# A change to a kernel

A Trainium2 kernel in raw Bass. Each change is traced through the code before it is run; then its result is given, and at the end why.

## The inputs

From the reference program:

~~~python
kernel_name = 'mk_conv_seq_d1_conv_nchw64_c0af1e'
_drawn_inputs = setup_inputs
def setup_inputs(seed: int = 0):
    np.random.seed(seed)
    _w = jnp.asarray
    def _rec_inputs():
        import jax
        import jax.numpy as jnp
        _gk = jax.random.key(seed)
        x = -0.000125 + 0.9999 * jax.random.normal(jax.random.fold_in(_gk, 1), (2, 64, 512, 512), jnp.float32)
        return x
    x = _rec_inputs()
    def _L0_conv_setup():
        import jax, jax.numpy as jnp
        import numpy as np
        from jax import lax
        _REC_LO = np.array([0.23037781330885523, 0.7148465705525415, 0.6308807679295904, -0.02798376941698385, -0.18703481171888114, 0.030841381835986965, 0.032883011666982945, -0.010597401784997278], dtype=np.float32)
        _DEC_LO = _REC_LO[::-1].copy()
        _DEC_HI = (_REC_LO * np.array([-1.0, 1.0] * 4, dtype=np.float32)).copy()
        _FLEN = 8
        _K = 0.1
        _LN_EPS = 1e-05
        def _dwt_last(x):
            pad = [(0, 0)] * (x.ndim - 1) + [(_FLEN - 1, _FLEN - 1)]
            xe = jnp.pad(x, pad, mode='symmetric')[..., 1:]
            L = xe.shape[-1]
            lhs = xe.reshape(-1, 1, L)
            rhs = jnp.stack([jnp.asarray(_DEC_LO[::-1]), jnp.asarray(_DEC_HI[::-1])])[:, None, :]
            y = lax.conv_general_dilated(lhs, rhs, window_strides=(2,), padding='VALID')
            y = y.reshape(x.shape[:-1] + (2, y.shape[-1]))
            return (y[..., 0, :], y[..., 1, :])
        def _dwt_axis(x, axis):
            x = jnp.swapaxes(x, axis, -1)
            a, d = _dwt_last(x)
            return (jnp.swapaxes(a, axis, -1), jnp.swapaxes(d, axis, -1))
        key = jax.random.key(seed)
        k1, k2, k3 = jax.random.split(key, 3)
        B, C, H, W = (2, 64, 512, 512)
        x = jax.random.normal(k1, (B, C, H, W), dtype=jnp.float32)
        conv_w = jax.random.normal(k2, (C, C), dtype=jnp.float32) * (1.0 / np.sqrt(C))
        conv_b = jax.random.normal(k3, (C,), dtype=jnp.float32) * 0.01
        ln_w = jnp.ones((C,), dtype=jnp.float32)
        ln_b = jnp.zeros((C,), dtype=jnp.float32)
        return {'x': x, 'conv_w': conv_w, 'conv_b': conv_b, 'ln_w': ln_w, 'ln_b': ln_b}
    _L0_conv_all = _L0_conv_setup()
    _L0_conv_in = {k: v for k, v in _L0_conv_all.items() if k in ('conv_w', 'conv_b', 'ln_w', 'ln_b', )}
    del _L0_conv_all
    return {
        "x": x,
        "L0_conv_conv_w": _L0_conv_in["conv_w"],
        "L0_conv_conv_b": _L0_conv_in["conv_b"],
        "L0_conv_ln_w": _L0_conv_in["ln_w"],
        "L0_conv_ln_b": _L0_conv_in["ln_b"],
    }
def setup_inputs(seed=0):
    import zlib
    import numpy as np
    out = dict(_drawn_inputs(seed))
    spreads = {'L0_conv_ln_w': (1.0, 0.2), 'L0_conv_ln_b': (0.0, 0.1)}
    factors = {'L0_conv_conv_b': 5.937}
    for name, (base, spread) in spreads.items():
        noise = np.random.default_rng([zlib.crc32(name.encode()), seed]).standard_normal(out[name].shape)
        drawn = base * np.exp(spread * noise) if base else spread * noise
        out[name] = jnp.asarray(drawn.astype(out[name].dtype))
    for name, factor in factors.items():
        out[name] = (out[name] * factor).astype(out[name].dtype)
    return out
~~~

## The kernel

This version passes the check below. Parts that the changes do not touch are left out, as marked.

~~~python
from contextlib import ExitStack
import concourse.bass as bass
from concourse import mybir
import numpy as np
F32 = mybir.dt.float32
F32R = mybir.dt.float32r
ALU = mybir.AluOpType
ACT = mybir.ActivationFunctionType
AX = mybir.AxisListType
B, C, H, W = 2, 64, 512, 512
P = 128
NIMG = B * C
TAPS = 8
# ... lines 14 to 26 stand in the diff
PAIRS = L + 1
RG = 4
TPS = B * RG
STEPS = PAIRS // RG
TRIPS = STEPS // 2
# ... lines 32 to 38 stand in the diff
    lo = np.array([0.23037781330885523, 0.7148465705525415, 0.6308807679295904, -0.02798376941698385,
                   -0.18703481171888114, 0.030841381835986965, 0.032883011666982945,
                   -0.010597401784997278], dtype=np.float32)
    hi = (lo * np.array([-1.0, 1.0] * 4, dtype=np.float32))[::-1]
    full = np.zeros((2, L, H), np.float32)
    for f, taps in enumerate((lo, hi)):
        for n in range(L):
            for k in range(TAPS):
                i = 2 * n - (TAPS - 2) + k
                i = -1 - i if i < 0 else 2 * H - 1 - i if i >= H else i
                full[f, n, i] += taps[k]
# ... lines 50 to 56 stand in the diff
    f = s - i
    return i, (0.0 if i < 0 else 1.0 if i + 1 >= L else 1.0 - f), (1.0 if i < 0 else 0.0 if i + 1 >= L else f)
def column_upsampler():
    up = np.zeros((MB, W), np.float32)
    for (w0, n), low in zip(SEG, SEGLOW):
        for w in range(w0, w0 + n):
            i, a, b = lerp(w)
            for k, v in ((i, a), (i + 1, b)):
                if v:
                    up[k - low, w] = v
    return up
def first_row(pair):
    return (8097 * pair - 2000) // 4096
def row_weights():
    f = np.zeros((2, C, PAIRS, 2), np.float32)
    seen = np.zeros(H, int)
    for pair in range(PAIRS):
        for g in range(2):
            h = tile_row(pair) + g
            i, a, b = lerp(h)
            if i + 1 == pair:
                seen[h] += 1
                f[0, :, pair, g], f[1, :, pair, g] = -a, -b
    assert (seen == 1).all()
    return f.reshape(P, 2 * PAIRS)
def tile_row(pair):
    return 0 if pair == 0 else H - 2 if pair == PAIRS - 1 else first_row(pair)
def selectors():
    p = np.arange(P)
    mean = np.zeros((P, TPS // VB, P // VB), np.float32)
    spread = np.zeros((P, TPS, P), np.float32)
    for v in range(TPS // VB):
        for at in (0, LOW):
            mean[p, v, at + 2 * v + p // C] = 1.0 / C
    for t in range(TPS):
        for at in (0, LOW):
# ... lines 93 to 100 stand in the diff
    with ExitStack() as ctx:
        def sb(name, shape, dt=F32):
            return ctx.enter_context(nc.sbuf_tensor(name, shape, dt))
# ... lines 104 to 109 stand in the diff
        mean_sel = sb("mean_sel", [P, TPS // VB, P // VB])
        spread_sel = sb("spread_sel", [P, TPS, P], F32R)
        minus_low = sb("minus_low", [P, 1])
        gate_one = sb("gate_one", [P, 1])
        ln_eps = sb("ln_eps", [P, 1])
        zero_row = sb("zero_row", [P, L])
        w_t = sb("w_t", [P, C])
        w_sum = sb("w_sum", [P, 1])
        w_cent = sb("w_cent", [P, C])
        b_rows = sb("b_rows", [P, C])
        b_sum = sb("b_sum", [P, 1])
        b_col = sb("b_col", [P, 1])
        b_cent = sb("b_cent", [P, 1])
# ... lines 123 to 133 stand in the diff
        q_lo = sb("q_lo", [MB, 2, 3, P], F32R)
        y_sq = sb("y_sq", [P, 2 * VB, W])
        y = sb("y", [P, 2, TPS, W])
        z = sb("z", [P, 2, TPS, W])
        def part(tensor, rows, at, shape):
            dims = [chr(ord("a") + i) for i in range(len(tensor.shape) - 1)]
            flat = tensor[:].rearrange(f"p {' '.join(dims)} -> p ({' '.join(dims)})")
            n = int(np.prod(shape))
            to = [chr(ord("a") + i) for i in range(len(shape))]
            ap = flat[0:rows, at:at + n].rearrange(f"p ({' '.join(to)}) -> p {' '.join(to)}",
# ... lines 144 to 156 stand in the diff
        vr = sb("vr", [P, W])
        vrr = sb("vrr", [P, W])
        rstd = sb("rstd", [P, W])
        r_hi = sb("r_hi", [P, W], F32R)
# ... lines 161 to 166 stand in the diff
        dve_chain = sem("dve_chain")
# ... lines 168 to 181 stand in the diff
        resid_done = sem("resid_done")
        scaled_done = sem("scaled_done")
        m_done = sem("m_done")
# ... lines 185 to 204 left out
        norm_done = sem("norm_done")
        relu_done = [sem(f"relu_done{b}") for b in range(B)]
# ... lines 207 to 217 stand in the diff
            return banks[:, 2 + t % 4, :]
        v_bank = banks[:, 6, :]
        def z_tile(k):
            return z[:, k // TPS % 2, k % TPS, :]
        bc_bank = banks[:, 7, :]
        @block.sync
        def _(sp):
            def load_image(i, u):
# ... lines 226 to 231 stand in the diff
            sp.dma_start(w_t[:], bass.AP(conv_wt.tensor, 0, [[0, 2], [C, C], [1, C]])).then_inc(const_in, 16)
            for col, src in ((b_col, conv_b), (lnw_col, ln_w), (lnb_col, ln_b)):
                sp.dma_start(col[:], bass.AP(src.tensor, 0, [[0, 2], [1, C], [1, 1]])).then_inc(const_in, 16)
            sp.dma_start(b_rows[:], bass.AP(conv_b.tensor, 0, [[0, P], [1, C]])).then_inc(const_in, 16)
            sp.wait_ge(cleared, 1)
# ... lines 237 to 248 stand in the diff
                    load_image(2 * p + u, u)
                    if store:
                        store_m(p - M_LAG, u)
            for p in range(1, M_LAG):
                images(p, store=False)
            with sp.Fori(M_LAG, NIMG // 2) as p:
                images(p)
            def load_x(step, u, t):
                b, r = t // RG, t % RG
                pair = RG * step + r
                low = tile_row(pair) if isinstance(step, int) else first_row(pair)
                if not (isinstance(step, int) and step < 2):
                    sp.wait_ge(y_done, TPS * step - 2 * TPS + t + 1)
                sp.dma_start(x_rows[r % 2 * C:(r % 2 + 1) * C, u, b, r // 2],
                             x[b, :, bass.ds(low, 2), :]).then_inc(xr_landed[u][b], 16)
            def load_m(step, u, b):
                if not (isinstance(step, int) and step < 2):
                    sp.wait_ge(q_done, TPS * step - 2 * TPS + RG * b + RG)
                for s in range(2):
                    src = m_dram[b * C:(b + 1) * C, bass.ds(RG * step + s, RG), :]
                    sp.dma_start(m_rows[s * C:(s + 1) * C, u, b], src).then_inc(mr_landed[u][b], 16)
            for t in range(RG):
# ... lines 271 to 292 stand in the diff
                for t in range(TPS):
                    if t % RG == 0:
                        load_m(n, u, t // RG)
                    load_x(n, u, t)
            for n in range(2, 6):
                step(n, n % 2)
# ... lines 299 to 307 stand in the diff
            def store_row(g, b, step, r, u):
                pair = RG * step + r
                low = tile_row(pair) if isinstance(pair, int) else first_row(pair)
                t = RG * b + r % RG
                pool.dma_start(out[b, :, bass.ds(low + g, 1), :].rearrange("c h w -> c (h w)"),
                               z[g * C:(g + 1) * C, u if r >= 0 else 1 - u, t, :]
                               ).then_inc(z_stored[g][b][r % 2], 16)
            def store_z(step, u, j):
                b, r = j % B, j // B
                if not (isinstance(step, int) and step == 0 and r == 0):
# ... lines 318 to 322 left out
            def step(n, u):
                for j in range(TPS):
                    store_z(n, u, j)
            step(0, 0)
            step(1, 1)
            with pool.Fori(1, TRIPS) as p:
# ... lines 329 to 331 left out
            for b in range(B):
                for i in range(2):
                    pool.wait_ge(z_stored[0][b][i], 16 * ((PAIRS - i) // 2))
# ... lines 335 to 382 stand in the diff
                if r == 0:
# ... lines 384 to 386 left out
                if not (isinstance(p, int) and p == 0 and k < 2):
                    pe.wait_ge(q_copied, 2 * TPS * p + k - 1)
                for s in range(3):
                    last = nc.tensor.matmul(q_bank(k)[:, s, :], m_rows[:, u, b, r, SEGLOW[s]:SEGLOW[s] + MB],
                                            w_rows[:, u, 2 * r:2 * r + 2, :].rearrange("p g c -> p (g c)"),
                                            start=True, stop=True)
                last.then_inc(q_done, 1)
            def conv_x_ready(p, k):
# ... lines 395 to 397 left out
                if not (isinstance(p, int) and p == 0 and k < 4):
                    pe.wait_ge(y_copied, 2 * TPS * p + k - 2)
            def conv_x(k):
                u, b, r = k // TPS, k % TPS // RG, k % RG
                for g in range(2):
                    for t in range(2):
                        rows = slice(t * C, (t + 1) * C)
                        nc.tensor.matmul(y_bank(k + t)[g * C:(g + 1) * C, :], w_cent[rows, :],
                                         x_rows[rows, u, b, r // 2, g, :],
                                         start=True, stop=False, skip_group_check=True)
            def up(p, k):
                o = y_bank(k)
                pe.wait_ge(q_copied, 2 * TPS * p + k + 1)
                for s, (w0, n) in enumerate(SEG):
                    for part in (q_hi, q_lo):
                        last = nc.tensor.matmul(o[:, w0:w0 + n], part[:, k % 2, s, :], up_w[:, w0:w0 + n],
                                                start=False, stop=(s == 2 and part is q_lo), skip_group_check=True)
                last.then_inc(y_done, 1)
            def variances(p, k):
# ... lines 417 to 420 left out
                for t in range(VB):
                    rows = slice(P // VB * t, P // VB * (t + 1))
                    last = nc.tensor.matmul(v_bank[rows, :], mean_sel[:, v, :], y_sq[:, (k + t) % (2 * VB), :],
                                            start=(v == 0), stop=(v == TPS // VB - 1))
                last.then_inc(v_done, 1)
            def spread(p, k, first=False):
# ... lines 427 to 429 left out
                if not (first and k < 1):
# ... lines 431 to 433 left out
            def trip(p, first=False, last=False):
                tiles = TPS if last else 2 * TPS
                for k in range(tiles):
                    if k % VB == 2 and not (first and k == 2):
# ... lines 438 to 440 left out
                    if not (last and k == tiles - 1):
# ... lines 442 to 444 left out
                    if not (first and k < LAG):
# ... lines 446 to 454 stand in the diff
                trip(p)
            trip(TRIPS, last=True)
# ... lines 457 to 459 left out
        @block.scalar
# ... lines 461 to 519 stand in the diff
                    act.wait_ge(y_done, 2 * TPS * p + k - 1)
                nc.scalar.copy(q_hi[:, k % 2], q_bank(k)).then_inc(qhi_done, 1)
            def square_y(p, k):
                act.wait_ge(y_done, 2 * TPS * p + k + 1)
                if k % VB == 0 and not (isinstance(p, int) and p == 0 and k < 2 * VB):
                    act.wait_ge(v_done, 2 * TPS // VB * p + k // VB - 1)
                nc.scalar.activation(y_sq[:, k % (2 * VB), :], y_bank(k), ACT.Square, bias=b_cent[:]
                                     ).then_inc(ysq_done, 1)
                if not (isinstance(p, int) and p == 0):
                    act.wait_ge(norm_done, 2 * TPS * p + k - 2 * TPS + 1)
                nc.scalar.activation(y[:, k // TPS, k % TPS, :], y_bank(k), ACT.Identity, scale=lnw_col[:],
                                     bias=b_scaled[:]).then_inc(y_copied, 1)
            def first_rsqrt(n, u, first):
                act.wait_ge(v_done, TPS // VB * n + TPS // VB)
                if not first:
                    act.wait_ge(rstd_done, n)
                nc.scalar.activation(lvar[:], v_bank, ACT.Ln, bias=ln_eps[:]).then_inc(lvar_done, 1)
                act.wait_ge(lvar_done, n + 1)
                nc.scalar.activation(r_try[:], lvar[:], ACT.Exp, scale=-0.5).then_inc(rtry_done, 1)
            def trip(p, first=False, last=False):
                tiles = TPS if last else 2 * TPS
                for k in range(tiles):
                    if not (last and k == tiles - 1):
                        copy_q(p, k + 1)
                    if k % TPS == 2 and not (first and k == 2):
                        first_rsqrt(2 * p + k // TPS - 1, 1 - k // TPS, first)
                    if k >= 1:
                        square_y(p, k - 1)
                    elif not first:
# ... lines 549 to 551 left out
            trip(0, first=True)
            with act.Fori(1, TRIPS) as p:
                trip(p)
            trip(TRIPS, last=True)
# ... lines 556 to 558 left out
        def _(dve):
# ... lines 560 to 585 stand in the diff
                    dve.wait_ge(rec_done, n)
                    nc.vector.scalar_tensor_tensor(resid[:], energy, GATE_ONE, rec[:, u],
# ... lines 588 to 621 stand in the diff
            nc.vector.reduce_sum(w_sum[:], w_t[:], AX.X)
            nc.vector.reduce_sum(b_sum[:], b_rows[:], AX.X).then_inc(dve_chain, 1)
            dve.wait_ge(dve_chain, 1)
            nc.vector.scalar_tensor_tensor(w_cent[:], w_sum[:].to_broadcast([P, C]), -1.0 / C, w_t[:],
                                           ALU.mult, ALU.add)
            nc.vector.scalar_tensor_tensor(b_cent[:], b_sum[:], -1.0 / C, b_col[:], ALU.mult, ALU.add
                                           ).then_inc(dve_chain, 1)
            dve.wait_ge(dve_chain, 2)
# ... lines 630 to 648 stand in the diff
                f = rows_f[:, bass.ds((2 * p + u) * WCOLS, WCOLS)]
                nc.vector.tensor_tensor(w_rows[:, u], f.unsqueeze(2).to_broadcast([P, WCOLS, C]),
                                        w_cent[:].unsqueeze(1).to_broadcast([P, WCOLS, C]),
                                        ALU.mult).then_inc(wr_done, 1)
            def relu(p, k):
                dve.wait_ge(norm_done, 2 * TPS * p + k + 1)
                zt = z_tile(k)
                nc.vector.tensor_scalar(zt, zt, lnb_col[:], 0.0, ALU.add, ALU.max
                                        ).then_inc(relu_done[k % TPS // RG], 16)
            def split_q(p, k):
                dve.wait_ge(qhi_done, 2 * TPS * p + k + 1)
                if not (isinstance(p, int) and p == 0 and k < 2):
# ... lines 661 to 663 left out
            def read_variance(n, u, first):
                dve.wait_ge(lvar_done, n + 1)
                if not first:
                    dve.wait_ge(vr_done, n)
                nc.vector.tensor_scalar(var[:], v_bank, LN_EPS, None, ALU.add).then_inc(var_done, 1)
            def newton(n, part):
                if part == 0:
                    dve.wait_ge(rtry_done, n + 1)
                    dve.wait_ge(var_done, n + 1)
                    nc.vector.tensor_tensor(vr[:], var[:], r_try[:], ALU.mult).then_inc(vr_done, 1)
                if part == 1:
                    dve.wait_ge(vr_done, n + 1)
                    nc.vector.scalar_tensor_tensor(vrr[:], vr[:], -0.5, r_try[:],
                                                   ALU.mult, ALU.mult).then_inc(vrr_done, 1)
                if part == 2:
                    dve.wait_ge(vrr_done, n + 1)
                    nc.vector.scalar_tensor_tensor(rstd[:], vrr[:], 1.5, r_try[:],
                                                   ALU.add, ALU.mult).then_inc(rstd_done, 1)
            def split_r(n, u, part):
# ... lines 683 to 687 left out
                if part == 1:
# ... lines 689 to 691 left out
                    nc.vector.scalar_tensor_tensor(r_parts[:, u, :], r_hi[:].bitcast(F32), minus_low[:], rstd[:],
                                                   ALU.mult, ALU.add).then_inc(r_done, 1)
            def normalise(p, k):
# ... lines 695 to 702 left out
                nc.vector.tensor_tensor(z_tile(k), bc_bank, y[:, k2 // TPS, k2 % TPS, :], ALU.mult).then_inc(norm_done, 1)
            def trip(p, first=False, last=False):
                tiles = TPS if last else 2 * TPS
                for k in range(tiles):
                    u, at = k // TPS, k % TPS
# ... lines 708 to 734 left out
            trip(0, first=True)
            trip(1)
            with dve.Fori(2, TRIPS) as p:
                trip(p)
            trip(TRIPS, last=True)
            read_variance(STEPS - 1, 0, False)
            for part in range(3):
                newton(STEPS - 1, part)
            for part in range(2):
                split_r(STEPS - 1, 0, part)
# ... lines 745 to 748 left out
_OUTS = [((B, C, H, W), 'float32')]
def kernel(**inputs):
# ... lines 751 to 755 left out
    arrays, args = {}, []
# ... lines 757 to 763 stand in the diff
        arrays[f"in_{name}_dram"] = a
# ... lines 765 to 768 left out
    build(nc, *args)
# ... lines 770 to 772 left out
~~~

## The check

Each version is built for the chip and then run in the instruction-level simulator with its race detector on. The run must end, and the outputs must be finite and agree with the reference within bounds. A version can fail by a data race, a semaphore race, a deadlock, NaN or inf, wrong values, a read of memory that it has not written, or a refusal by the build. The simulator fills memory that was never written with NaN and refuses most reads of bytes that still belong to an earlier tile. The race detector takes semaphore waits and drains, with what follows from them, as order. Queue order serves between TensorE's matmuls and transposes, except in the row-tile case below; on another engine it does not order a compute instruction's write after an earlier compute instruction's read, whatever the distance. It also counts as data races, when nothing orders them, two engines on one PSUM bank and 32-partition quadrant, reads included; two matmuls from different row tiles of one tiling mode into one bank and quadrant; and two Pool instructions in which different Q7 cores both read or both write the same 16 partitions, the cores being counted from each operand's start partition. A wait on an engine's compute instruction covers its earlier compute instructions. Most reads of SBUF or PSUM bytes last written under another tensor's name are refused, padding included.

## Change 1, to the kernel above

~~~diff
--- before.py
+++ after.py
@@ -14,13 +14,21 @@
 L = (H + TAPS - 1) // 2
 NB = H // P
 BW = P // 2 + 3
+HB = 64
+QW = HB // 2 + 3
 HALF = P + 3
-LAP = 2 * HALF - L
+MAIN = 2 * P
+TAIL = L - MAIN
+TIMG = 16
+TROWS = 6
+TP = TROWS * TIMG
+TGROUP = 64
+NTAIL = NIMG // TGROUP
+LAGS = 9
 K_GATE = 0.1
 LN_EPS = 1e-5
 GATE_ONE = 1.0 + 1e-8 / K_GATE ** 2
 MB = 88
-MSTART = [0, MB, 2 * HALF - MB]
 MPAD = L + 2
 SEG = [(0, 172), (172, 170), (342, 170)]
 SEGLOW = [0, 86, L - MB]
@@ -32,7 +40,7 @@
 WCOLS = 2 * RG
 VB = 4
 LOW = P // VB // 2
-M_LAG = 3
+M_LAG = 2
 Z_LAG = 5
 LAG = TPS + 6
 def filter_bands():
@@ -50,7 +58,11 @@
     bands = np.zeros((P, NB, 2, BW), np.float32)
     for q in range(NB):
         bands[:, q] = full[:, q * BW - 3 * q:q * BW - 3 * q + BW, q * P:(q + 1) * P].transpose(2, 0, 1)
-    return bands
+    sums = np.stack((bands, bands * np.array([1.0, -1.0], np.float32)[:, None]), axis=3)
+    tail = np.zeros((TROWS, TIMG, 2, TAIL, TIMG), np.float32)
+    for i in range(TIMG):
+        tail[:, i, :, :, i] = full[:, MAIN:, H - TROWS:].transpose(2, 0, 1)
+    return bands, sums, tail.reshape(TP, 2 * TAIL * TIMG)
 def lerp(n):
     s = (n + 0.5) * L / H - 0.5
     i = int(np.floor(s))
@@ -93,8 +105,9 @@
             spread[at + P // VB * (t % VB) + 2 * (t // VB) + p // C, t, p] = 1.0
     minus_low = -(p % (P // VB) >= LOW).astype(np.float32)[:, None]
     return mean, spread, minus_low
-def build(nc, x, conv_wt, conv_b, ln_w, ln_b, c_bands, c_up, c_rows, c_mean, c_spread, c_low, out):
+def build(nc, x, conv_wt, conv_b, ln_w, ln_b, c_bands, c_sums, c_tail, c_up, c_rows, c_mean, c_spread, c_low, out):
     m_dram = nc.dram_tensor("m_scratch", (NIMG, MPAD, L), F32, kind="Internal").ap()
+    x_tail = x.rearrange("b (k j i) h w -> i (b k j) h w", i=TIMG, j=TGROUP // TIMG)
     x_img = x.rearrange("b c (q p) w -> (b c) p q w", p=P)
     x_rows_of = x.rearrange("b c h w -> b h c w")
     out_rows_of = out.rearrange("b c h w -> b h c w")
@@ -104,6 +117,8 @@
         def sem(name):
             return ctx.enter_context(nc.semaphore(name))
         bands = sb("bands", [P, NB, 2, BW])
+        sums = sb("sums", [P, NB, 2, 2, BW])
+        tail_band = sb("tail_band", [TP, 2 * TAIL * TIMG])
         up_in = sb("up_in", [MB, W])
         up_w = sb("up_w", [MB, W], F32R)
         rows_f = sb("rows_f", [P, 2 * PAIRS])
@@ -123,11 +138,11 @@
         b_scaled = sb("b_scaled", [P, 1])
         lnw_col = sb("lnw_col", [P, 1])
         lnb_col = sb("lnb_col", [P, 1])
-        rec = sb("rec", [MB, 2, 3, L])
-        resid = sb("resid", [MB, 3, L])
-        scaled = sb("scaled", [MB, 3, L])
+        rec = sb("rec", [P, 2, 4, HALF])
+        resid = sb("resid", [P, 4, HALF])
+        scaled = sb("scaled", [P, 2, 2, HALF])
         x_rows = sb("x_rows", [P, 2, B, RG // 2, 2, W])
-        m_out = sb("m_out", [MB, 2, 3, L])
+        m_out = sb("m_out", [P, 2, 2, L])
         m_rows = sb("m_rows", [P, 2, B, RG, L])
         w_rows = sb("w_rows", [P, 2, WCOLS, C])
         q_hi = sb("q_hi", [MB, 2, 3, P], F32R)
@@ -144,13 +159,13 @@
                                                    **dict(zip(to[:-1], shape[:-1])))
             return ap, at + n
         x_in, _ = part(y, P, 0, (2, NB, W))
-        hfilt, _ = part(x_rows, P, 2 * TPS * W - 2 * NB * 2 * 2 * HALF, (2, NB, 2, 2 * HALF))
+        hfilt, _ = part(x_rows, P, 2 * TPS * W - 2 * NB * 2 * MAIN, (2, NB, 2, MAIN))
         spread_in, _ = part(x_rows, P, 0, (TPS, P))
-        sq, _ = part(y_sq, MB, 0, (3, 2, L))
-        uv, at = part(z, MB, 0, (2, 3, 2, L))
-        det, at = part(z, MB, at, (2, 3, L))
-        energy, at = part(z, MB, at, (3, L))
-        logd, _ = part(z, MB, at, (3, L))
+        sq, _ = part(y_sq, P, 0, (2, 2, 2, HALF))
+        sd, at = part(z, P, 0, (2, 2, 2, 2, HALF))
+        energy, at = part(z, P, at, (4, HALF))
+        logd, at = part(z, P, at, (4, HALF))
+        x_last, _ = part(z, TP, at, (NIMG // TIMG, W))
         var = sb("var", [P, W])
         lvar = sb("lvar", [P, W])
         r_try = sb("r_try", [P, W])
@@ -161,6 +176,7 @@
         r_parts = sb("r_parts", [P, 2, W], F32R)
         banks = ctx.enter_context(nc.psum_tensor("banks", [P, 8, 512], F32))
         bands_in = sem("bands_in")
+        sums_in = sem("sums_in")
         const_in = sem("const_in")
         cleared = sem("cleared")
         pads_out = sem("pads_out")
@@ -168,14 +184,17 @@
         ready = sem("ready")
         x_landed = [sem(f"x_landed{i}") for i in range(2)]
         m_stored = [sem(f"m_stored{i}") for i in range(2)]
+        tail_in = sem("tail_in")
+        tail_stored = sem("tail_stored")
+        first_done = sem("first_done")
+        upper_done = [sem(f"upper_done{j}") for j in range(4)]
+        unit_open = sem("unit_open")
         h_done = sem("h_done")
-        h_act = sem("h_act")
-        h_dve = sem("h_dve")
+        h_copied = [sem(f"h_copied{q}") for q in range(NB)]
+        w_done = sem("w_done")
+        sd_done = [sem(f"sd_done{k}") for k in range(2)]
         folded = sem("folded")
-        w_done = sem("w_done")
-        uv_done = sem("uv_done")
         sq_done = sem("sq_done")
-        det_done = sem("det_done")
         energy_done = sem("energy_done")
         log_done = sem("log_done")
         rec_done = sem("rec_done")
@@ -207,11 +226,12 @@
         NCONST = 10
         WREADY = 1
         block = ctx.enter_context(nc.Block())
-        def h_bank(col_block):
-            pair = banks[:, 2 * (col_block % 2):2 * (col_block % 2) + 2, 0:2 * HALF]
-            return pair.rearrange("p h (f n) -> p h f n", f=2)
-        def w_bank(row_block):
-            return banks[0:MB, 4 + 2 * (row_block % 2):6 + 2 * (row_block % 2), 0:L]
+        def h_bank(q):
+            return banks[:, q, :].rearrange("p (f n) -> p f n", f=2)
+        def w_bank(v):
+            return banks[:, 4 + v, 0:2 * HALF].rearrange("p (s n) -> p s n", s=2)
+        def w_banks(blk):
+            return banks[:, 4 + 2 * blk:6 + 2 * blk, 0:2 * HALF].rearrange("p h (s n) -> p h s n", s=2)
         def q_bank(t):
             return banks[0:MB, t % 2, 0:3 * P].rearrange("p (s m) -> p s m", s=3)
         def y_bank(t):
@@ -226,6 +246,7 @@
                 sp.dma_start(x_in[:, u], x_img[i]).then_inc(x_landed[u], 16)
             sp.dma_start(bands[:], c_bands).then_inc(bands_in, 16)
             load_image(0, 0)
+            sp.dma_start(sums[:], c_sums).then_inc(sums_in, 16)
             for dst, src in ((up_in[:], c_up), (rows_f[:], c_rows),
                              (mean_sel[:], c_mean), (spread_in, c_spread), (minus_low[:], c_low)):
                 sp.dma_start(dst, src).then_inc(const_in, 16)
@@ -237,12 +258,13 @@
             sp.dma_start(m_dram[:, 0, :], zero_row[:]).then_inc(pads_out, 16)
             sp.dma_start(m_dram[:, MPAD - 1, :], zero_row[:]).then_inc(pads_out, 16)
             load_image(1, 1)
+            sp.dma_start(tail_band[:], c_tail).then_inc(tail_in, 16)
+            for r in range(TROWS):
+                sp.dma_start(x_last[r * TIMG:(r + 1) * TIMG], x_tail[:, :, H - TROWS + r, :]).then_inc(tail_in, 16)
             def store_m(i2, u):
-                sp.wait_ge(m_done, 2 * i2 + u + 1)
-                for k, at, rows, n in ((0, 0, MB, 0), (1, 0, P - MB, MB),
-                                       (1, HALF - MB, L - MB - P, P), (2, 0, MB, L - MB)):
-                    sp.dma_start(m_dram[2 * i2 + u, 1 + n:1 + n + rows, :],
-                                 m_out[at:at + rows, u, k, :]).then_inc(m_stored[u], 16)
+                sp.wait_ge(m_done, 4 * i2 + 2 * u + 2)
+                sp.dma_start(m_dram[2 * i2 + u, 1:1 + MAIN, :].rearrange("(k p) n -> p k n", p=P),
+                             m_out[:, u]).then_inc(m_stored[u], 16)
             def images(p, store=True):
                 for u in range(2):
                     sp.wait_ge(h_done, 8 * p + NB * u - NB)
@@ -271,22 +293,21 @@
                 load_x(0, 0, t)
             sp.wait_ge(pads_out, 32)
             for u in range(2):
-                sp.wait_ge(m_stored[u], 4 * 16 * (C // 2))
+                sp.wait_ge(m_stored[u], 16 * (C // 2))
             for u in range(2):
                 load_m(u, u, 0)
             for i2 in range(NIMG // 2 - M_LAG, NIMG // 2 - 1):
                 for u in range(2):
                     store_m(i2, u)
-            sp.wait_ge(w_done, 3 * (NIMG - 1))
             for t in range(RG, TPS):
                 load_x(0, 0, t)
-            sp.wait_ge(w_done, 3 * NIMG)
+            sp.wait_ge(w_done, 4 * (NIMG + NTAIL))
             for t in range(TPS):
                 load_x(1, 1, t)
             for u in range(2):
                 store_m(NIMG // 2 - 1, u)
             for u in range(2):
-                sp.wait_ge(m_stored[u], 4 * 16 * (NIMG // 2))
+                sp.wait_ge(m_stored[u], 16 * (NIMG // 2))
             for u in range(2):
                 load_m(u, u, 1)
             def step(n, u):
@@ -299,9 +320,17 @@
             with sp.Fori(3, TRIPS) as p:
                 for u in range(2):
                     step(2 * p + u, u)
+            sp.wait_ge(tail_stored, 16 * TAIL * 2 * NTAIL)
             step(STEPS - 1, 0)
         @block.gpsimd
         def _(pool):
+            for i in range(NTAIL):
+                pool.wait_ge(m_done, 2 * (NIMG + i + 1))
+                for blk in range(2):
+                    img = TGROUP * i + 2 * TIMG * blk
+                    for n in range(TAIL):
+                        pool.dma_start(m_dram[img:img + 2 * TIMG, 1 + MAIN + n, :],
+                                       m_out[2 * TIMG * n:2 * TIMG * (n + 1), i % 2, blk, :]).then_inc(tail_stored, 16)
             def stored_before(g, b, step, r):
                 if not (isinstance(step, int) and RG * step + r < 0):
                     pool.wait_ge(z_stored[g][b][r % 2], 16 * (RG // 2) * step + 16 * (r // 2) + 16)
@@ -335,48 +364,111 @@
                     pool.wait_ge(z_stored[1][b][i], 16 * (PAIRS // 2))
         @block.tensor
         def _(pe):
-            def h_filters(i2, u, first=False):
-                pe.wait_ge(x_landed[u], 16 * i2 + 16)
+            def h_ready(i2, u, q):
+                if q == 0:
+                    pe.wait_ge(x_landed[u], 16 * i2 + 16)
+                if not (isinstance(i2, int) and 2 * i2 + u == 0):
+                    for c in (q, q + 1):
+                        pe.wait_ge(h_copied[c], 2 * i2 + u)
+            def w_ready(i2, u, blk):
+                if not (isinstance(i2, int) and 2 * i2 + u == 0):
+                    pe.wait_ge(sd_done[blk], 2 * i2 + u)
+            def h_part(u, r, q, k):
+                rows, at = slice(HB * r, HB * r + HB), HB // 2 * r
+                n = min(QW, MAIN - HB * k - at)
+                for c in range(2):
+                    last = nc.tensor.matmul(h_bank(q)[HB * c:HB * c + HB, :, HB * k + at:HB * k + at + n],
+                                            x_in[rows, u, k, P * q + HB * c:P * q + HB * c + HB],
+                                            bands[rows, k, :, at:at + n], start=(r == 0 and k == 0),
+                                            stop=(r == 1 and k == NB - 1), skip_group_check=True)
+                return last
+            def w_part(u, r, v, k):
+                rows, at = slice(HB * r, HB * r + HB), HB // 2 * r
+                blk, q, f = v // 2, 2 * (v % 2) + k // 2, k % 2
+                for c in range(2):
+                    last = nc.tensor.matmul(w_bank(v)[HB * c:HB * c + HB, :, HB * (k // 2) + at:HB * (k // 2) + at + QW],
+                                            hfilt[rows, u, q, 1 - f, P * blk + HB * c:P * blk + HB * c + HB],
+                                            sums[rows, q, f, :, at:at + QW], start=(r == 0 and k == 0),
+                                            stop=(r == 1 and k == 3), skip_group_check=True)
+                return last
+            def upper(i2, u, n):
+                n2, v, unit, k = i2 + u, 1 - u, n // 4, n % 4
+                if n % 8 == 0:
+                    if unit < NB:
+                        h_ready(n2, v, unit)
+                    else:
+                        w_ready(i2, u, unit // 2 - 2)
+                    pe.sem_inc(unit_open, 1)
+                last = h_part(v, 0, unit, k) if unit < NB else w_part(u, 0, unit - NB, k)
+                if n % 8 == 7:
+                    last.then_inc(first_done if isinstance(i2, int) and i2 < 0 else upper_done[n // 8], 1)
+            def lower(i2, u, n):
+                v, unit, k = 1 - u, n // 4, n % 4
+                if n % 8 == 0:
+                    if isinstance(i2, int) and i2 < 0:
+                        pe.wait_ge(first_done, n // 8 + 1)
+                    elif isinstance(i2, int) and i2 == NIMG // 2 - 1 and u == 1:
+                        pe.wait_ge(upper_done[n // 8], NIMG)
+                    else:
+                        pe.wait_ge(upper_done[n // 8], 2 * i2 + u + 1)
+                    pe.sem_inc(unit_open, 1)
+                last = h_part(v, 1, unit, k) if unit < NB else w_part(u, 1, unit - NB, k)
+                if k == 3:
+                    last.then_inc(h_done if unit < NB else w_done, 1)
+            def step(i2, u, first=False, after=True):
+                for n in range(8 * NB):
+                    if after or n >= 4 * NB:
+                        upper(i2, u, n)
+                    if n < LAGS and not first:
+                        lower(i2 - 1 + u, 1 - u, 8 * NB - LAGS + n)
+                    elif n >= LAGS and (after or n >= 4 * NB + LAGS):
+                        lower(i2, u, n - LAGS)
+            pe.wait_ge(bands_in, 16)
+            for n in range(4 * NB):
+                upper(-1, 1, n)
+                if n >= LAGS:
+                    lower(-1, 1, n - LAGS)
+            for n in range(4 * NB - LAGS, 4 * NB):
+                lower(-1, 1, n)
+            pe.wait_ge(sums_in, 16)
+            step(0, 0, first=True)
+            step(0, 1)
+            with pe.Fori(1, NIMG // 2 - 1) as p:
+                step(p, 0)
+                step(p, 1)
+            step(NIMG // 2 - 1, 0)
+            step(NIMG // 2 - 1, 1, after=False)
+            for n in range(LAGS):
+                lower(NIMG // 2 - 1, 1, 8 * NB - LAGS + n)
+            def h_tail(i):
                 for q in range(NB):
-                    if not (first and q < 2):
-                        done = 8 * i2 + NB * u + q - 1
-                        pe.wait_ge(h_act, done)
-                        pe.wait_ge(h_dve, done)
-                    o = h_bank(q)
-                    for k in range(NB):
-                        n = 64 * (k % 2)
-                        last = nc.tensor.matmul(o[:, k // 2, :, n:n + BW], x_in[:, u, k, q * P:(q + 1) * P],
-                                                bands[:, k], start=(k % 2 == 0), stop=(k % 2 == 1),
-                                                skip_group_check=True)
+                    pe.wait_ge(h_copied[q], NIMG + i)
+                    for j in range(TGROUP // TIMG):
+                        o = banks[:, q, 0:TGROUP // TIMG * TP].rearrange("p (f k n j i) -> p f k n j i", f=2, k=2, n=TAIL, j=2)
+                        last = nc.tensor.matmul(o[:, :, j // 2, :, j % 2],
+                                                x_last[:, TGROUP // TIMG * i + j, P * q:P * q + P],
+                                                tail_band[:].rearrange("p (f n i) -> p f n i", f=2, n=TAIL),
+                                                start=True, stop=True)
                     last.then_inc(h_done, 1)
-            def w_filters(i2, u, first=False):
-                pe.wait_ge(folded, 2 * i2 + u + 1)
-                for k in range(3):
-                    if not (first and k < 2):
-                        done = 6 * i2 + 3 * u + k - 1
-                        pe.wait_ge(uv_done, done)
-                    o = w_bank(3 * u + k)
-                    for f in range(2):
-                        for q in range(NB):
-                            last = nc.tensor.matmul(o[:, f, 64 * q:64 * q + BW],
-                                                    hfilt[:, u, q, 1 - f, MSTART[k]:MSTART[k] + MB],
-                                                    bands[:, q, f, :], start=(q == 0), stop=(q == NB - 1),
-                                                    skip_group_check=True)
+            def w_tail(i):
+                parts = hfilt[:, i % 2].rearrange("p q f n -> p q (f n)")[:, :, 0:TGROUP // TIMG * TP].rearrange(
+                    "p q (f k m) -> p q f k m", f=2, k=2)
+                for copied in h_copied:
+                    pe.wait_ge(copied, NIMG + i + 1)
+                for v in range(4):
+                    if v % 2 == 0:
+                        pe.wait_ge(sd_done[v // 2], NIMG + i)
+                    for k in range(4):
+                        blk, q, f = v // 2, 2 * (v % 2) + k // 2, k % 2
+                        last = nc.tensor.matmul(w_bank(v)[0:TP, :, HB * (k // 2):HB * (k // 2) + BW],
+                                                parts[:, q, 1 - f, blk], sums[:, q, f],
+                                                start=(k == 0), stop=(k == 3), skip_group_check=True)
                     last.then_inc(w_done, 1)
-            pe.wait_ge(bands_in, 16)
-            h_filters(0, 0, first=True)
-            h_filters(0, 1)
-            w_filters(0, 0, first=True)
-            h_filters(1, 0)
-            w_filters(0, 1)
-            with pe.Fori(1, NIMG // 2 - 1) as p:
-                h_filters(p, 1)
-                w_filters(p, 0)
-                h_filters(p + 1, 0)
-                w_filters(p, 1)
-            h_filters(NIMG // 2 - 1, 1)
-            w_filters(NIMG // 2 - 1, 0)
-            w_filters(NIMG // 2 - 1, 1)
+            pe.wait_ge(tail_in, 16 * (TROWS + 1))
+            for i in range(NTAIL):
+                h_tail(i)
+            for i in range(NTAIL):
+                w_tail(i)
             def conv_m(p, k):
                 p, k = p + k // (2 * TPS), k % (2 * TPS)
                 u, b, r = k // TPS, k % TPS // RG, k % RG
@@ -446,9 +538,8 @@
                         spread(p, k - LAG, first)
                     up(p, k)
             pe.wait_ge(ready, WREADY)
-            for bank_user in (h_act, h_dve):
-                pe.wait_ge(bank_user, NB * NIMG)
-            pe.wait_ge(uv_done, 3 * NIMG)
+            for bank_user in (*h_copied, *sd_done):
+                pe.wait_ge(bank_user, NIMG + NTAIL)
             conv_m(0, 0)
             trip(0, first=True)
             with pe.Fori(1, TRIPS) as p:
@@ -461,59 +552,69 @@
         def _(act):
             nc.scalar.preload_act_table_set("natural_log_exp_and_others")
             act.wait_ge(cleared, 1)
-            def copy_h(i2, u, q):
+            def copy_h(i2, u, q, n=2 * MAIN):
                 act.wait_ge(h_done, 8 * i2 + NB * u + q + 1)
-                if q == 0 and not (isinstance(i2, int) and i2 == 0):
-                    act.wait_ge(w_done, 6 * i2 + 3 * u - 3)
-                nc.scalar.copy(hfilt[:, u, q, :, 0:HALF], h_bank(q)[:, 0]).then_inc(h_act, 1)
-            def copy_uv(i2, u, k):
-                act.wait_ge(w_done, 6 * i2 + 3 * u + k + 1)
-                if k == 0 and not (isinstance(i2, int) and i2 == 0):
-                    act.wait_ge(det_done, 2 * i2 + u - 1)
-                    act.wait_ge(sq_done, 2 * i2 + u - 1)
-                nc.scalar.copy(uv[:, u, k], w_bank(3 * u + k)).then_inc(uv_done, 1)
+                if q == 1 and not (isinstance(i2, int) and i2 == 0):
+                    act.wait_ge(w_done, 8 * i2 + 4 * u - 4)
+                nc.scalar.copy(hfilt[:, u, q].rearrange("p f n -> p (f n)")[:, 0:n], banks[:, q, 0:n]).then_inc(h_copied[q], 1)
+            def copy_sd(i2, u, blk):
+                act.wait_ge(w_done, 8 * i2 + 4 * u + 2 * blk + 2)
+                if blk == 0 and not (isinstance(i2, int) and i2 == 0):
+                    act.wait_ge(scaled_done, 2 * i2 + u - 1)
+                nc.scalar.copy(sd[:, u, blk].rearrange("p h s n -> p h (s n)"),
+                               banks[:, 4 + 2 * blk:6 + 2 * blk, 0:2 * HALF]).then_inc(sd_done[blk], 1)
             def squares(i2, u):
-                act.wait_ge(uv_done, 6 * i2 + 3 * u + 3)
-                if not (isinstance(i2, int) and i2 == 0 and u == 0):
+                act.wait_ge(folded, 2 * i2 + u + 1)
+                if not (isinstance(i2, int) and 2 * i2 + u == 0):
                     act.wait_ge(energy_done, 2 * i2 + u)
-                nc.scalar.activation(sq, uv[:, u], ACT.Square, scale=1.0 / K_GATE).then_inc(sq_done, 1)
+                nc.scalar.activation(sq, sd[:, u], ACT.Square, scale=0.5 ** 0.5 / K_GATE).then_inc(sq_done, 1)
             def log(i2, u):
                 act.wait_ge(energy_done, 2 * i2 + u + 1)
-                if not (isinstance(i2, int) and i2 == 0 and u == 0):
+                if not (isinstance(i2, int) and 2 * i2 + u == 0):
                     act.wait_ge(rec_done, 2 * i2 + u)
-                nc.scalar.activation(logd, energy, ACT.Ln, bias=gate_one[0:MB, :]).then_inc(log_done, 1)
+                nc.scalar.activation(logd, energy, ACT.Ln, bias=gate_one[:]).then_inc(log_done, 1)
             def exp(i2, u):
                 act.wait_ge(log_done, 2 * i2 + u + 1)
                 if not (isinstance(i2, int) and i2 == 0):
-                    act.wait_ge(m_done, 2 * i2 + u - 1)
+                    act.wait_ge(m_done, 4 * i2 + 2 * u - 2)
                 nc.scalar.activation(rec[:, u], logd, ACT.Exp, scale=-1.0).then_inc(rec_done, 1)
             def step(i2, u, before=True, after=True):
                 n2, b2, v = i2 + u, i2 - 1 + u, 1 - u
-                for q in range(NB):
-                    if after:
-                        copy_h(n2, v, q)
-                    if before and q == 1:
-                        squares(b2, v)
-                for k in range(3):
-                    copy_uv(i2, u, k)
-                    if before and k == 0:
-                        log(b2, v)
-                    if before and k == 1:
-                        exp(b2, v)
-            for q in range(NB):
+                if before:
+                    copy_sd(b2, v, 1)
+                if after:
+                    copy_h(n2, v, 1)
+                if before:
+                    squares(b2, v)
+                if after:
+                    copy_h(n2, v, 3)
+                if before:
+                    log(b2, v)
+                copy_sd(i2, u, 0)
+                if before:
+                    exp(b2, v)
+            for q in (1, 3):
                 copy_h(0, 0, q)
             step(0, 0, before=False)
             step(0, 1)
-            step(1, 0)
-            step(1, 1)
-            with act.Fori(2, NIMG // 2 - 1) as p:
+            with act.Fori(1, NIMG // 2 - 1) as p:
                 step(p, 0)
                 step(p, 1)
             step(NIMG // 2 - 1, 0)
             step(NIMG // 2 - 1, 1, after=False)
+            copy_sd(NIMG // 2 - 1, 1, 1)
+            for i in range(NTAIL):
+                for q in (1, 3):
+                    copy_h(NIMG // 2, i, q, TGROUP // TIMG * TP)
             squares(NIMG // 2 - 1, 1)
             log(NIMG // 2 - 1, 1)
             exp(NIMG // 2 - 1, 1)
+            for i in range(NTAIL):
+                for blk in range(2):
+                    copy_sd(NIMG // 2, i, blk)
+                squares(NIMG // 2, i)
+                log(NIMG // 2, i)
+                exp(NIMG // 2, i)
             def copy_q(p, k):
                 act.wait_ge(q_done, 2 * TPS * p + k + 1)
                 if not (isinstance(p, int) and p == 0 and k < 2):
@@ -560,26 +661,23 @@
             nc.vector.memset(gate_one[:], GATE_ONE)
             nc.vector.memset(ln_eps[:], LN_EPS)
             nc.vector.memset(zero_row[:], 0.0).then_inc(cleared, 1)
-            def copy_h(i2, u, q):
+            def copy_h(i2, u, q, n=2 * MAIN):
                 dve.wait_ge(h_done, 8 * i2 + NB * u + q + 1)
                 if q == 0 and not (isinstance(i2, int) and i2 == 0):
-                    dve.wait_ge(w_done, 6 * i2 + 3 * u - 3)
-                nc.vector.tensor_copy(hfilt[:, u, q, :, HALF:2 * HALF], h_bank(q)[:, 1]).then_inc(h_dve, 1)
+                    dve.wait_ge(w_done, 8 * i2 + 4 * u - 4)
+                nc.vector.tensor_copy(hfilt[:, u, q].rearrange("p f n -> p (f n)")[:, 0:n], banks[:, q, 0:n]
+                                      ).then_inc(h_copied[q], 1)
             def fold(i2, u):
-                dve.wait_ge(h_act, 8 * i2 + NB * u + NB)
-                dve.wait_ge(h_dve, 8 * i2 + NB * u + NB)
-                both = hfilt[:, u, :, :, HALF:HALF + LAP]
-                nc.vector.tensor_tensor(both, both, hfilt[:, u, :, :, HALF - LAP:HALF], ALU.add).then_inc(folded, 1)
-            def detail(i2, u):
-                dve.wait_ge(uv_done, 6 * i2 + 3 * u + 3)
-                if not (isinstance(i2, int) and i2 == 0):
-                    dve.wait_ge(scaled_done, 2 * i2 + u - 1)
-                nc.vector.tensor_tensor(det[:, u], uv[:, u, :, 0, :], uv[:, u, :, 1, :], ALU.add).then_inc(det_done, 1)
+                for done in sd_done:
+                    dve.wait_ge(done, 2 * i2 + u + 1)
+                nc.vector.tensor_tensor(sd[:, u, :, 1, :, 0:HALF - P], sd[:, u, :, 0, :, P:HALF],
+                                        sd[:, u, :, 1, :, 0:HALF - P], ALU.add).then_inc(folded, 1)
             def energies(i2, u):
                 dve.wait_ge(sq_done, 2 * i2 + u + 1)
-                if not (isinstance(i2, int) and i2 == 0 and u == 0):
+                if not (isinstance(i2, int) and 2 * i2 + u == 0):
                     dve.wait_ge(resid_done, 2 * i2 + u)
-                nc.vector.tensor_tensor(energy, sq[:, :, 0, :], sq[:, :, 1, :], ALU.add).then_inc(energy_done, 1)
+                parts = sq.rearrange("p k h s n -> p (k h) s n")
+                nc.vector.tensor_tensor(energy, parts[:, :, 0], parts[:, :, 1], ALU.add).then_inc(energy_done, 1)
             def gate(i2, u, part):
                 n = 2 * i2 + u + 1
                 if part == 0:
@@ -588,34 +686,38 @@
                                                    ALU.add, ALU.mult).then_inc(resid_done, 1)
                 if part == 1:
                     dve.wait_ge(resid_done, n)
-                    dve.wait_ge(det_done, n)
-                    nc.vector.scalar_tensor_tensor(scaled[:], resid[:], -2.0, det[:, u],
+                    nc.vector.scalar_tensor_tensor(scaled[:].rearrange("p k h n -> p (k h) n"), resid[:], -2.0,
+                                                   sd[:, u].rearrange("p k h s n -> p (k h) s n")[:, :, 0],
                                                    ALU.add, ALU.mult).then_inc(scaled_done, 1)
                 if part == 2:
                     dve.wait_ge(scaled_done, n)
-                    if not (isinstance(i2, int) and i2 == 0):
-                        dve.wait_ge(m_stored[u], 4 * 16 * i2)
-                    nc.vector.tensor_tensor(m_out[:, u], scaled[:], rec[:, u], ALU.mult).then_inc(m_done, 1)
+                    if isinstance(i2, int) and i2 >= NIMG // 2:
+                        dve.wait_ge(m_stored[u], 16 * (NIMG // 2))
+                    elif not (isinstance(i2, int) and i2 == 0):
+                        dve.wait_ge(m_stored[u], 16 * i2)
+                    r = rec[:, u].rearrange("p (k h) n -> p k h n", k=2)
+                    nc.vector.tensor_tensor(m_out[:, u, :, 0:P], scaled[:, :, 0, 0:P], r[:, :, 0, 0:P], ALU.mult
+                                            ).then_inc(m_done, 1)
+                    nc.vector.tensor_tensor(m_out[:, u, :, P:L], scaled[:, :, 1], r[:, :, 1], ALU.mult
+                                            ).then_inc(m_done, 1)
             def step(i2, u, before=True, after=True):
                 n2, b2, v = i2 + u, i2 - 1 + u, 1 - u
-                two_before = not (isinstance(i2, int) and i2 == 0)
-                for q in range(NB):
-                    if after:
-                        copy_h(n2, v, q)
-                    if two_before and q == 1:
-                        gate(i2 - 1, u, 0)
-                    if before and q == 2:
-                        energies(b2, v)
+                two_before = not (isinstance(i2, int) and 2 * i2 + u < 2)
+                if before:
+                    fold(b2, v)
+                if two_before:
+                    gate(i2 - 1, u, 0)
+                    gate(i2 - 1, u, 1)
                 if after:
-                    fold(n2, v)
+                    copy_h(n2, v, 0)
+                if two_before:
+                    gate(i2 - 1, u, 2)
+                if after:
+                    copy_h(n2, v, 2)
                 if before:
-                    detail(b2, v)
-                if two_before:
-                    gate(i2 - 1, u, 1)
-                    gate(i2 - 1, u, 2)
-            for q in range(NB):
+                    energies(b2, v)
+            for q in (0, 2):
                 copy_h(0, 0, q)
-            fold(0, 0)
             dve.wait_ge(const_in, 16 * NCONST)
             nc.vector.tensor_copy(spread_sel[:], spread_in)
             nc.vector.tensor_copy(up_w[:], up_in[:])
@@ -630,19 +732,25 @@
             nc.vector.tensor_tensor(b_scaled[:], b_cent[:], lnw_col[:], ALU.mult).then_inc(ready, 1)
             step(0, 0, before=False)
             step(0, 1)
-            step(1, 0)
-            step(1, 1)
-            with dve.Fori(2, NIMG // 2 - 1) as p:
+            with dve.Fori(1, NIMG // 2 - 1) as p:
                 step(p, 0)
                 step(p, 1)
             step(NIMG // 2 - 1, 0)
             step(NIMG // 2 - 1, 1, after=False)
+            fold(NIMG // 2 - 1, 1)
             for part in range(3):
                 gate(NIMG // 2 - 1, 0, part)
+            for i in range(NTAIL):
+                for q in (0, 2):
+                    copy_h(NIMG // 2, i, q, TGROUP // TIMG * TP)
             energies(NIMG // 2 - 1, 1)
-            detail(NIMG // 2 - 1, 1)
             for part in range(3):
                 gate(NIMG // 2 - 1, 1, part)
+            for i in range(NTAIL):
+                fold(NIMG // 2, i)
+                energies(NIMG // 2, i)
+                for part in range(3):
+                    gate(NIMG // 2, i, part)
             def row_weights_of(p, u, first=False):
                 if not first:
                     dve.wait_ge(q_done, 2 * TPS * p + TPS * u - TPS)
@@ -757,7 +865,8 @@
     given = [(name, inputs[name]) for name in _INS]
     given[1] = ("conv_w_transposed", _np.asarray(given[1][1]).T)
     mean, spread, minus_low = selectors()
-    given += [("bands", filter_bands()), ("up", column_upsampler()), ("rows", row_weights()),
+    bands, sums, tail = filter_bands()
+    given += [("bands", bands), ("sums", sums), ("tail", tail), ("up", column_upsampler()), ("rows", row_weights()),
               ("mean", mean), ("spread", spread), ("minus_low", minus_low)]
     for name, a in given:
         a = _np.ascontiguousarray(a)
~~~

### Trace

1. The diff, in order.
- Constants: HB=64, QW=35, HALF=131, MAIN=256, TAIL=3, TP=96, NTAIL=2, LAGS=9; M_LAG goes from 3 to 2.
- `filter_bands` also returns `sums` and `tail`; `build` takes them, and `x_tail` is a view of x.
- SBUF: new `sums` and `tail_band`; `rec`, `resid`, `scaled` and `m_out` are reshaped; `hfilt`, `sq`, `sd`, `energy`, `logd` and `x_last` are views of x_rows, y_sq and z.
- Semaphores: `h_copied[4]`, `sd_done[2]`, `upper_done[4]`, `first_done`, `unit_open`, `tail_in`, `tail_stored` and `sums_in` come in; h_act, h_dve, uv_done and det_done go.
- Banks: h in 0-3, w in 4-7.
- SP: one store per image, changed waits, tail loads. Pool: tail stores.
- PE: 64-row tiles, upper and lower, then the tail. ACT and DVE: new pipeline. Host: two more inputs.

2. Arithmetic of the filters. L=259 and BW=67. Input row i reaches outputs from (i-1)/2 to (i+6)/2, so rows 0-63 of a block touch 0..34 and rows 64-127 touch 32..66. `at = HB // 2 * r` with width 35 covers both. For h, k=3, r=1 the width is min(35, 256-192-32)=32, which drops outputs 256-258. Those need rows 506-511 only (517 reflects to 506), which is TROWS=6. `tail[:, i, :, :, i]` has shape [6,2,3], matching the transpose. With `sums` giving s=u+v and d=u-v, u²+v²=(s²+d²)/2, matching `scale=0.5 ** 0.5 / K_GATE`, and the detail is s, index 0.

3. Halves. w_bank v%2=0 covers columns 0..130 and v%2=1 covers 128..258. `fold` adds 128:131 of half 0 into 0:3 of half 1. m_out takes 0:128 from half 0 and 131 values from half 1: 259. This agrees.

4. View sizes. hfilt starts at 8192-4096=4096, exactly the u=1 half of x_rows. sd 2096 + 524 + 524 + x_last 4096 = 7240 of 8192. sq is 1048 of 4096. Per-partition SBUF changes by +4288+384-2024-1012-1012-2072, a decrease.

5. Do two row tiles meet in one bank? Upper writes rows 0:64 of K, lower rows 64:128, both into the same bank. The Trainium skill's PSUM page says different row tiles may not access one bank together. Lower waits at `n % 8 == 0` for `upper_done[n // 8]`, raised at upper n=7, 15, 23, 31, one per step, value 2*i2+u+1. With LAGS=9, lower 0 comes after upper 9, so the wait refers to work already issued. At upper n=9 (bank 2) lower is in bank 0; at n=16 (bank 4) lower 7 is in bank 1; at n=0 lower 23 is in bank 5. Reuse by upper waits for `h_copied[c]` or `sd_done[blk]`, which follow lower's h_done or w_done. The bank pairs stay apart.

6. Accumulation. `start` is set only at r=0, k=0, for each c, clearing the bank on two quadrants each. Later matmuls overwrite clear columns and add to set ones; lower columns 35..63 start clear. Every column 0..255 per f, and 0..130 per s, gets written.

7. Does w read hfilt before it is copied? In step j, units 0 and 2 wait `h_copied[c] >= j+1` on all four banks. The last step has `after=False`, so those waits vanish. There upper n=16 waits sd_done[0]>=127, ACT's copy_sd of image 126, issued after ACT's copies 1 and 3 of image 127 and after log of image 125. That log waits energy_done>=126, which DVE raises after copies 0 and 2 of image 127. The order follows transitively.

8. hfilt overwrite: copy_h for image m waits w_done>=4(m-1), covering images to m-2, and lower's completion covers upper. x_in reload waits h_done>=4(2p+u-1), likewise sound.

9. Gate buffers. copy_sd(j,0) waits scaled_done>=j-1; that value rests on rec, log, energy and sq, so ACT's own earlier read is ordered too. sq waits energy_done; energy waits resid_done; rec waits m_done for image j-2 (two counts each). Can `scaled` be rewritten while gate part 2 of the preceding image reads it? Part 1 waits resid_done, an instruction issued after that read, which covers it.

10. Stores. m_stored[u] could be met by several stores, but DVE writes m_out only at m_stored>=16*i2, so store i2 follows the landing of store i2-1. The wait for 16*32 therefore means b=0 is complete.

11. Deadlock. ACT step j first needs w_done 4j, reached at PE step j, n=8; PE there needs copies of image j, from step j-1. DVE energies in step j need squares, which need fold, needing ACT's first copy. No cycle. SP holds store 63 until w_done 520. w_tail(1) needs sd_done>=129, ACT's copy_sd(64,0), waiting only scaled_done>=127; DVE's gate(64,0,2), waiting m_stored 1024, comes after and blocks none of that. Gate 63 needs stores up to 62, issued before SP's wait. It drains.

12. Tail. tail_in reaches 7*16=112. h_tail writes 4 pieces of 96 columns, order (f k n j i); w_tail takes m=(n j i), 96 rows, so partition 32n+16(j%2)+i. Pool stores 32 rows per n to image 64i+32blk, which matches. Partitions 96-127 of banks 4-7 hold older finite sums and are never stored. m_done waits of 258 and 260 agree with two counts per image. SP waits 16*12=192 before step 64, the first to read rows 257-259; step 63 reads at most 256.

13. x_rows. Removing the wait before load_x(0,0,4..7) is covered: hfilt no longer touches u=0. load_x(1,1) waits 520. Before conv, PE waits 130 on all copy semaphores, so the banks are free.

14. Operands. K=96 and M=96 start at partition 0; 64-row tiles start at 0 or 64, outputs likewise. Copies span at most 512 fp32 per bank. squares has four free dims, contiguous. GpSimd gets DMA only. `pe.sem_inc(unit_open, 1)` is never waited on.

15. Forecast: no fault survives. The riskiest new access is the lower row tile adding into the upper's bank, closed by `pe.wait_ge(upper_done[n // 8], 2 * i2 + u + 1)`. Remaining doubt lies in the builder's view of the four-dim activation and of `sem_inc`.

Verdict before the run: it passes the check (chance of passing: 80 in 100).

### Result

The version passed the check.

## Why change 1 passed

A near version failed with a data race:

~~~text
PsumBankConflict: PSUM bank conflict (core 0): PE WRITE(banks) and the earlier PE WRITE(banks) both use PSUM bank 0, partitions 0-31, and nothing orders them: the earlier instruction is PE instruction #7 and engine PE is only synchronized with PE instructions through #0. PSUM collision: two Tensor Engine matmuls from different row tiles (stationary operands at SBUF partitions 0 and 64, tiling mode 64x64) write the same PSUM bank quadrant (partitions 0-63 and 0-63) without ordering. The PE array runs different row tiles of one tiling mode concurrently; on trn2 this is NRT error 1004 (PSUM_COLLISION) at 4 or more fp32 columns per matmul and silently wrong sums at 1-2 columns.
[cut]
~~~

From that version to this one (the hunks that bear on the fault; 5 others are left out):

~~~diff
--- before.py
+++ after.py
@@ -25,5 +25,5 @@
 TGROUP = 64
 NTAIL = NIMG // TGROUP
-LAGS = 5
+LAGS = 9
 K_GATE = 0.1
 LN_EPS = 1e-5
@@ -187,9 +187,11 @@
         tail_in = sem("tail_in")
         tail_stored = sem("tail_stored")
+        first_done = sem("first_done")
+        upper_done = [sem(f"upper_done{j}") for j in range(4)]
+        unit_open = sem("unit_open")
         h_done = sem("h_done")
-        h_act = sem("h_act")
-        h_dve = sem("h_dve")
+        h_copied = [sem(f"h_copied{q}") for q in range(NB)]
         w_done = sem("w_done")
-        sd_done = sem("sd_done")
+        sd_done = [sem(f"sd_done{k}") for k in range(2)]
         folded = sem("folded")
         sq_done = sem("sq_done")
@@ -367,11 +369,9 @@
                     pe.wait_ge(x_landed[u], 16 * i2 + 16)
                 if not (isinstance(i2, int) and 2 * i2 + u == 0):
-                    pe.wait_ge((h_dve, h_act)[q % 2], 4 * i2 + 2 * u - 2 + q // 2 + 1)
-            def w_ready(i2, u, v):
-                if v == 0:
-                    for copied in (h_dve, h_act):
-                        pe.wait_ge(copied, 4 * i2 + 2 * u + 2)
-                if v % 2 == 0 and not (isinstance(i2, int) and 2 * i2 + u == 0):
-                    pe.wait_ge(sd_done, 4 * i2 + 2 * u - 2 + v // 2 + 1)
+                    for c in (q, q + 1):
+                        pe.wait_ge(h_copied[c], 2 * i2 + u)
+            def w_ready(i2, u, blk):
+                if not (isinstance(i2, int) and 2 * i2 + u == 0):
+                    pe.wait_ge(sd_done[blk], 2 * i2 + u)
             def h_part(u, r, q, k):
                 rows, at = slice(HB * r, HB * r + HB), HB // 2 * r
@@ -394,36 +394,43 @@
             def upper(i2, u, n):
                 n2, v, unit, k = i2 + u, 1 - u, n // 4, n % 4
-                if unit < NB:
-                    if k == 0:
+                if n % 8 == 0:
+                    if unit < NB:
                         h_ready(n2, v, unit)
-                    h_part(v, 0, unit, k)
-                else:
-                    if k == 0:
-                        w_ready(i2, u, unit - NB)
-                    w_part(u, 0, unit - NB, k)
-            def lower(u, n):
+                    else:
+                        w_ready(i2, u, unit // 2 - 2)
+                    pe.sem_inc(unit_open, 1)
+                last = h_part(v, 0, unit, k) if unit < NB else w_part(u, 0, unit - NB, k)
+                if n % 8 == 7:
+                    last.then_inc(first_done if isinstance(i2, int) and i2 < 0 else upper_done[n // 8], 1)
+            def lower(i2, u, n):
                 v, unit, k = 1 - u, n // 4, n % 4
+                if n % 8 == 0:
+                    if isinstance(i2, int) and i2 < 0:
+                        pe.wait_ge(first_done, n // 8 + 1)
+                    elif isinstance(i2, int) and i2 == NIMG // 2 - 1 and u == 1:
+                        pe.wait_ge(upper_done[n // 8], NIMG)
+                    else:
+                        pe.wait_ge(upper_done[n // 8], 2 * i2 + u + 1)
+                    pe.sem_inc(unit_open, 1)
                 last = h_part(v, 1, unit, k) if unit < NB else w_part(u, 1, unit - NB, k)
                 if k == 3:
                     last.then_inc(h_done if unit < NB else w_done, 1)
-            def step(i2, u):
+            def step(i2, u, first=False, after=True):
                 for n in range(8 * NB):
-                    upper(i2, u, n)
-                    if n < LAGS:
-                        lower(1 - u, 8 * NB - LAGS + n)
-                    else:
-                        lower(u, n - LAGS)
+                    if after or n >= 4 * NB:
+                        upper(i2, u, n)
+                    if n < LAGS and not first:
+                        lower(i2 - 1 + u, 1 - u, 8 * NB - LAGS + n)
+                    elif n >= LAGS and (after or n >= 4 * NB + LAGS):
+                        lower(i2, u, n - LAGS)
             pe.wait_ge(bands_in, 16)
             for n in range(4 * NB):
                 upper(-1, 1, n)
                 if n >= LAGS:
-                    lower(1, n - LAGS)
+                    lower(-1, 1, n - LAGS)
+            for n in range(4 * NB - LAGS, 4 * NB):
+                lower(-1, 1, n)
             pe.wait_ge(sums_in, 16)
-            for n in range(8 * NB):
-                upper(0, 0, n)
-                if n < LAGS:
-                    lower(1, 4 * NB - LAGS + n)
-                else:
-                    lower(0, n - LAGS)
+            step(0, 0, first=True)
             step(0, 1)
             with pe.Fori(1, NIMG // 2 - 1) as p:
@@ -431,15 +438,10 @@
                 step(p, 1)
             step(NIMG // 2 - 1, 0)
+            step(NIMG // 2 - 1, 1, after=False)
             for n in range(LAGS):
-                lower(0, 8 * NB - LAGS + n)
-            for n in range(4 * NB, 8 * NB):
-                upper(NIMG // 2 - 1, 1, n)
-                if n >= 4 * NB + LAGS:
-                    lower(1, n - LAGS)
-            for n in range(LAGS):
-                lower(1, 8 * NB - LAGS + n)
+                lower(NIMG // 2 - 1, 1, 8 * NB - LAGS + n)
             def h_tail(i):
                 for q in range(NB):
-                    pe.wait_ge((h_dve, h_act)[q % 2], 2 * (NIMG + i) - 2 + q // 2 + 1)
+                    pe.wait_ge(h_copied[q], NIMG + i)
                     for j in range(TGROUP // TIMG):
                         o = banks[:, q, 0:TGROUP // TIMG * TP].rearrange("p (f k n j i) -> p f k n j i", f=2, k=2, n=TAIL, j=2)
~~~

The likeliest break was the lower row tile adding into a bank that the upper row tile had just written. `h_part` and `w_part` issue rows 0:64 (`r=0`) and rows 64:128 (`r=1`) into the same bank, in columns that overlap only in part.

The rule is on the Trainium skill's PSUM page and in the message: different row tiles of one tiling mode may not write one bank quadrant unordered, and queue order does not separate them. Here `lower` waits at `n % 8 == 0` for `first_done` in the prologue and `upper_done[n // 8]` later, raised by the last upper matmul of that bank pair (`n % 8 == 7`). `LAGS = 9` issues upper 9 before lower 0, so the increment from upper 7 precedes the wait in the queue. Reuse by the next upper is held by `h_copied` on both banks of a pair, or by `sd_done[blk]`.

The near version had `LAGS = 5` and a `lower` with no wait. After upper 5, `lower(1, 0)` wrote bank 0 with nothing but queue order behind upper 0 to 3. The message names bank 0, stationary partitions 0 and 64, and PE synchronized only through #0. The exact pair is likely one of those upper matmuls and lower 0. The separate roles of the `unit_open` increments and the split copy semaphores were not run.

The trace in hindsight. The forecast was right, and step 5 decided it: `upper_done[n // 8]` orders the two row tiles. It leaves out that the prologue uses `first_done`, and that the last step raises only `upper_done[2]` and `upper_done[3]`, to 128, which its lowers 16 to 31 need.

Step 11 is false in "waiting only scaled_done>=127": `copy_sd(64,0)` also waits `w_done` at 514 and 516 for blocks 0 and 1, and follows `exp(63,1)` on ACT, which waits `m_done` 252. Those counts come from `w_tail(0)` and from image 125, issued earlier, so no deadlock follows.

Step 15's doubts about the four-dimension activation and `sem_inc` are settled for the build and simulator; a chip run is not run.

To carry over. When a matmul's contraction is split into different row tiles of one tiling mode that accumulate in one PSUM bank quadrant, check that a semaphore raised by the earlier tile's last matmul in that bank, or by a later matmul, is waited on, directly or through another engine, before the later tile's first, or that an explicit drain stands between them, and, with a wait, that the issue lag places the increment before the wait.
